# Degree totals, scaled-support hand-off to the tensor engine, and column-block prefetch order in the blocked GNN kernel

A Trainium2 kernel in raw Bass, reviewed for correctness before it was run.

## The reference

~~~python
import numpy as np
import jax
import jax.numpy as jnp
def _softmax(x, axis=-1):
    return jax.nn.softmax(x, axis=axis)
def _gelu(x):
    return jax.nn.gelu(x, approximate=True)
def _silu(x):
    return jax.nn.silu(x)
def _sigmoid(x):
    return jax.nn.sigmoid(x)
def _layernorm(x, axis=-1, eps=1e-05):
    m = jnp.mean(x, axis=axis, keepdims=True)
    v = jnp.var(x, axis=axis, keepdims=True)
    return (x - m) / jnp.sqrt(v + eps)
def _scatter_add(tgt, idx, src, axis=0):
    return tgt.at[idx].add(src)
def _segment_sum(src, seg, n):
    return jax.ops.segment_sum(src, seg, n)
kernel_name = 'mk_adj_preln_d1_adj_r2_d2340b'
def setup_inputs(seed: int=0):
    np.random.seed(seed)
    _w = jnp.asarray
    def _rec_inputs():
        import jax
        import jax.numpy as jnp
        _gk = jax.random.key(seed)
        x = -0.0005207 + 1.001 * jax.random.normal(jax.random.fold_in(_gk, 1), (8192, 128), jnp.float32)
        _a = jax.random.bernoulli(jax.random.fold_in(_gk, 2), 0.000244141, (8192, 8192))
        _a = jnp.logical_or(_a, jnp.swapaxes(_a, -1, -2))
        _a = jnp.logical_or(_a, jnp.eye(8192, dtype=bool))
        _af = _a.astype(jnp.float32)
        _af = _af * jax.random.uniform(jax.random.fold_in(_gk, 3), (8192, 8192), jnp.float32, 0.05, 1)
        adj = _af
        return (x, adj)
    x, adj = _rec_inputs()
    def _L0_gnn_setup():
        import jax, jax.numpy as jnp
        import numpy as np
        N = 4096
        D_IN = 128
        D_OUT = 128
        key = jax.random.key(seed)
        k1, k2, k3 = jax.random.split(key, 3)
        x = jax.random.normal(k1, (N, D_IN), dtype=jnp.float32)
        adj = jax.random.uniform(k2, (N, N), dtype=jnp.float32)
        W = jax.random.normal(k3, (D_OUT, D_IN), dtype=jnp.float32) * (1.0 / np.sqrt(D_IN))
        return {'x': x, 'adj': adj, 'W': W}
    _L0_gnn_all = _L0_gnn_setup()
    _L0_gnn_in = {k: v for k, v in _L0_gnn_all.items() if k in ('W',)}
    del _L0_gnn_all
    return {'x': x, 'adj': adj, 'L0_gnn_W': _L0_gnn_in['W']}
def reference(x, adj, L0_gnn_W):
    import jax
    import jax.numpy as jnp
    def _L0_gnn_ref(x, adj, W):
        import jax, jax.numpy as jnp
        import numpy as np
        N = 4096
        D_IN = 128
        D_OUT = 128
        A_hat = adj + jnp.eye(adj.shape[0], dtype=adj.dtype)
        d_inv_sqrt = jnp.sum(A_hat, axis=1) ** (-0.5)
        A_norm = d_inv_sqrt[:, None] * A_hat * d_inv_sqrt[None, :]
        support = x @ W.T
        out = A_norm @ support
        return jax.nn.relu(out)
    h = jnp.maximum(_layernorm(x, axis=-1), 0.0)
    x = x + _L0_gnn_ref(h, adj, L0_gnn_W)
    return x
_drawn_inputs = setup_inputs
def setup_inputs(seed=0):
    import zlib
    import numpy as np
    out = dict(_drawn_inputs(seed))
    spreads = {}
    factors = {}
    for name, (base, spread) in spreads.items():
        noise = np.random.default_rng([zlib.crc32(name.encode()), seed]).standard_normal(out[name].shape)
        drawn = base * np.exp(spread * noise) if base else spread * noise
        out[name] = jnp.asarray(drawn.astype(out[name].dtype))
    for name, factor in factors.items():
        out[name] = (out[name] * factor).astype(out[name].dtype)
    return out
~~~

## The kernel before

This version passed the check below.

~~~python
import concourse.bass as bass
from concourse import mybir
from contextlib import ExitStack
F32 = mybir.dt.float32
F32R = mybir.dt.float32r
ALU = mybir.AluOpType
ACT = mybir.ActivationFunctionType
AX = mybir.AxisListType
def gnn_kernel(nc: bass.Bass, x: bass.AP, adj: bass.AP, w: bass.AP, out: bass.AP):
    P = 128
    N, D = x.shape
    G = 512
    NB = N // G
    R = G // P
    NT = N // P
    VU = 4
    GROUPS = NB // VU
    KEPT = 2
    XC = 4
    TX = NT // XC
    EPS = 1e-5
    CHAIN_X = 6
    CHAIN_D = 1 + R
    adj_v = adj.rearrange("(i r p) j -> i p r j", r=R, p=P)
    x_v = x.rearrange("(t p) f -> p t f", p=P)
    out_v = out.rearrange("(t p) f -> p t f", p=P)
    ctx = ExitStack()
    with ctx:
        def sb(name, shape, dt=F32):
            return ctx.enter_context(nc.sbuf_tensor(name, shape, dt))
        def pb(name, shape):
            return ctx.enter_context(nc.psum_tensor(name, shape, F32))
        def sem(name):
            return ctx.enter_context(nc.semaphore(name))
        ident = sb("ident", [P, P])
        w_sb = sb("w_sb", [D, D])
        wT = sb("wT", [D, D])
        support = sb("support", [P, NT, D])
        acc = sb("acc", [D, N])
        col = [sb(f"col{i}", [P, R, G]) for i in range(VU)]
        row = [sb(f"row{i}", [P, R, G]) for i in range(VU)]
        hi = [sb(f"hi{i}", [P, 2 * G], F32R) for i in range(4)]
        lo = [sb(f"lo{i}", [P, 2 * G], F32R) for i in range(2)]
        diag = sb("diag", [P, R, G])
        above = [sb(f"above{i}", [P, R, G]) for i in range(2)]
        s_hi = [sb(f"s_hi{i}", [P, R, D], F32R) for i in range(2)]
        s_lo = [sb(f"s_lo{i}", [P, R, D], F32R) for i in range(2)]
        part = sb("part", [P, NT, NB])
        total = sb("total", [P, R])
        power = sb("power", [P, TX])
        empty, dve_empty = sb("empty", [P, VU]), sb("dve_empty", [P, VU])
        root = sb("root", [P, R])
        dinv = sb("dinv", [P, NT])
        stats = sb("stats", [P, NT, 6])
        mean = sb("mean", [P, NT])
        gap = sb("gap", [P, NT])
        var = sb("var", [P, NT])
        rstd = sb("rstd", [P, NT])
        shift = sb("shift", [P, NT])
        h = [sb(f"h{i}", [P, R, D]) for i in range(2)]
        hT = [sb(f"hT{i}", [D, R * P]) for i in range(2)]
        unread = [h[0].rearrange("p r d -> p (r d)"), h[1].rearrange("p r d -> p (r d)"), hT[0], hT[1]]
        side_unread = [[sb(f"side_unread{i}", [P, G])[:] for i in range(2)]]
        fin = [row[0][:, i, :] for i in range(2)]
        y = [row[0][:, 2 + i, :].rearrange("p (r d) -> p r d", d=D) for i in range(2)]
        xin = [row[3][:, i, :].rearrange("p (r d) -> p r d", d=D) for i in range(2)]
        o = [row[3][:, 2 + i, :].rearrange("p (r d) -> p r d", d=D) for i in range(2)]
        tp = [pb(f"tp{i}", [P, 2 * G]) for i in range(2)]
        prod = [pb(f"prod{i}", [P, G]) for i in range(2)]
        pre = [pb(f"pre{i}", [P, G]) for i in range(2)]
        side_unread.append([b[:] for b in pre])
        hT_bank, sup_bank = (pre[0], prod[0]), (pre[1], prod[1])
        ld_w, ident_ok, wT_ps, wT_ok = sem("ld_w"), sem("ident_ok"), sem("wT_ps"), sem("wT_ok")
        ld_x = [sem(f"ld_x{i}") for i in range(XC)]
        ld_col = [sem(f"ld_col{i}") for i in range(VU)]
        ld_diag, ld_above = sem("ld_diag"), [sem(f"ld_above{i}") for i in range(2)]
        ld_row = [sem(f"ld_row{i}") for i in range(VU)]
        stats_chain, stats_ok = sem("stats_chain"), sem("stats_ok")
        var_ok, rstd_ok, total_ok, root_ok = sem("var_ok"), sem("rstd_ok"), sem("total_ok"), sem("root_ok")
        h_ok, hT_ps, hT_ok, sup_ps, sup_ok = sem("h_ok"), sem("hT_ps"), sem("hT_ok"), sem("sup_ps"), sem("sup_ok")
        dve_row_done = sem("dve_row_done")
        row_done = sem("row_done")
        tp_done, hi_done, lo_done = sem("tp_done"), sem("hi_done"), sem("lo_done")
        used = sem("used")
        bank_free = sem("bank_free")
        degree_chain, s_ready = sem("degree_chain"), sem("s_ready")
        fin_ok, back_done, t_ok, y_ok, o_ok = sem("fin_ok"), sem("back_done"), sem("t_ok"), sem("y_ok"), sem("o_ok")
        ld_xin = [sem(f"ld_xin{i}") for i in range(2)]
        st_out = [sem(f"st_out{i}") for i in range(2)]
        passed = {e: sem(f"passed_{e}") for e in ("sp", "act", "dve", "pool")}
        block = ctx.enter_context(nc.Block())
        def stand(eng, name):
            eng.sem_inc(passed[name], 1)
        def later(k, par, g, c):
            g, c = g + (c + 1) // VU, (c + 1) % VU
            return (k + 1, 1 - par, 0, c) if isinstance(g, int) and g == GROUPS else (k, par, g, c)
        def is_last(k):
            return isinstance(k, int) and k == NB - 1
        def target(k, g, c):
            s = g * VU + c
            if isinstance(s, int) and s < KEPT:
                return (k - s) & (NB - 1) if isinstance(k, int) else (k + NB - s) & (NB - 1)
            return (k + 1 + s - KEPT) & (NB - 1)
        def within(value, least, most):
            return value if isinstance(value, int) else value.with_bounds(min_val=least, max_val=most)
        def leaving(n):
            return NB - 1 - n if isinstance(n, int) and n < KEPT else n - KEPT
        def either(eng, condition, then, otherwise):
            if isinstance(condition, bool):
                chosen = then if condition else otherwise
                if chosen is not None:
                    chosen()
                return
            with eng.If(condition):
                then()
            if otherwise is not None:
                with eng.Else():
                    otherwise()
        def summed(k, g, c):
            s = g * VU + c
            if is_last(k) or (isinstance(s, int) and s < KEPT):
                return False
            return s < NB - 1 - k + KEPT
        ROWS = NB - 1 - KEPT
        assert all(s * n * 5 >> 6 <= s and (s + 1) * n * 5 // 64 - s * n * 5 // 64 <= 1 and ROWS * n * 5 >> 6 == n
                   for n in range(ROWS + 1) for s in range(ROWS))
        def streamed(k, s):
            return (s * (ROWS - k) * 5) >> 6
        def in_row_stream(k, s):
            if (isinstance(k, int) and k >= ROWS) or (isinstance(s, int) and s >= ROWS):
                return False
            return streamed(k, s) < streamed(k, s + 1)
        def stream_block(k, s):
            return within(k + 1 + KEPT + streamed(k, s), 1 + KEPT, NB - 1)
        def groups(eng, body):
            def step(k, par):
                body(k, par, 0, False)
                with eng.Fori(1, GROUPS - 1) as g:
                    body(k, par, g, False)
                body(k, par, GROUPS - 1, True)
            with eng.Fori(0, NB // 2 - 1) as k2:
                for par in range(2):
                    step(k2 * 2 + par, par)
            step(NB - 2, 0)
            for g in range(GROUPS):
                body(NB - 1, 1, g, g == GROUPS - 1)
        assert KEPT * 2 == VU
        def visited(par, g, c):
            if isinstance(g, int) and g == 0 and c < KEPT:
                return diag if c == 0 else above[1 - par]
            return col[(KEPT * par + c - KEPT) % VU]
        def wait_visited(eng, k, par, g, c):
            if isinstance(g, int) and g == 0 and c < KEPT:
                if c == 0:
                    eng.wait_ge(ld_diag, 16 * (k + 1))
                else:
                    eng.wait_ge(ld_above[1 - par], 8 * (k - par) + 16)
            else:
                before = 16 // VU * (NB - KEPT) * (k - par)
                eng.wait_ge(ld_col[(KEPT * par + c - KEPT) % VU],
                            before + 16 * (g + 1 + ((NB - KEPT) * par + c - KEPT) // VU))
        def first_block(g, c):
            return (diag, above[0])[c] if isinstance(g, int) and g == 0 and c < KEPT else row[c]
        def wait_first(eng, g, c):
            if isinstance(g, int) and g == 0 and c < KEPT:
                eng.wait_ge((ld_diag, ld_above[0])[c], 16)
            else:
                eng.wait_ge(ld_row[c], 16 * (g if c < KEPT else g + 1))
        SIDE = {NB - 3: 0, NB - 2: 1}
        def side_block(k, par, s):
            if not isinstance(s, int) or s not in SIDE or is_last(k) or (s == NB - 2 and isinstance(k, int) and k == NB - 2):
                return None
            if s == NB - 3:
                return diag, k + 1, ld_diag, 16 * (k + 2)
            return above[1 - par], within(k + 2, 2, NB - 1), ld_above[1 - par], 8 * (k - par) + 32
        @block.sync
        def _(sp):
            def load(buffer, i, j, ready):
                sp.dma_start(buffer[:], adj_v[bass.ds(i, 1), :, :, bass.ds(j * G, G)]
                             .rearrange("a p r c -> (a p) r c")).then_inc(ready, 16)
            sp.dma_start(w_sb[:], w).then_inc(ld_w, 16)
            assert XC == VU
            for q in range(XC):
                sp.dma_start(support[:, q * TX:(q + 1) * TX, :], x_v[:, q * TX:(q + 1) * TX, :]).then_inc(ld_x[q], 16)
                if q == 0:
                    load(diag, 0, 0, ld_diag)
                elif q == 1:
                    load(above[0], 0, 1, ld_above[0])
                else:
                    load(row[q], 0, q, ld_row[q])
            for c in range(2):
                load(row[c], 0, VU + c, ld_row[c])
            for c in range(2, VU):
                sp.wait_ge(row_done, c + 1)
                sp.wait_ge(dve_row_done, c + 1)
                load(row[c], 0, VU + c, ld_row[c])
            with sp.Fori(2, GROUPS) as g:
                for c in range(VU):
                    sp.wait_ge(row_done, (g - 1) * VU + c + 1)
                    sp.wait_ge(dve_row_done, (g - 1) * VU + c + 1)
                    stand(sp, "sp")
                    load(row[c], 0, g * VU + c, ld_row[c])
            load(above[1], NB - 1, 0, ld_above[1])
            def step(k, par):
                for s in range(NB):
                    g, c = divmod(s, VU)
                    v = k * NB + s
                    if s >= KEPT:
                        if s >= KEPT + VU or not isinstance(k, int) or k > 0:
                            sp.wait_ge(lo_done, 2 * (v - VU - (0 if s >= KEPT + VU else KEPT)) + 2)
                            stand(sp, "sp")
                        n = (KEPT * par + s - KEPT) % VU
                        load(col[n], target(k, g, c), k, ld_col[n])
                    if is_last(k):
                        continue
                    if s == NB - 3:
                        load(diag, k + 1, k + 1, ld_diag)
                    if s == NB - 2 and not (isinstance(k, int) and k == NB - 2):
                        load(above[1 - par], within(k + 1, 1, NB - 2), within(k + 2, 2, NB - 1), ld_above[1 - par])
                    back = 2 * VU if 0 < s < VU and not (isinstance(k, int) and k == 0) else VU
                    sp.wait_ge(dve_row_done, v + NB - back + 1)
                    sp.wait_ge(row_done, v + NB - back + 1)
                    stand(sp, "sp")
                    either(sp, in_row_stream(k, s),
                           lambda: load(row[c], within(k + 1, 1, NB - 1), stream_block(k, s), ld_row[c]),
                           lambda: sp.sem_inc(ld_row[c], 16))
            step(0, 0)
            with sp.Fori(0, NB // 2 - 2) as k2:
                step(k2 * 2 + 1, 1)
                step(k2 * 2 + 2, 0)
            for k in range(NB - 3, NB):
                step(k, k % 2)
        @block.gpsimd
        def _(pool):
            nc.gpsimd.memset(ident[:], 0.0).then_inc(ident_ok, 1)
            pool.wait_ge(ident_ok, 1)
            nc.gpsimd.affine_select(out=ident[:], in_=ident[:], compare_op=ALU.not_equal, fill=1.0, base=0,
                                    pattern=[[-1, P]], channel_multiplier=1).then_inc(ident_ok, 1)
            nc.gpsimd.memset(power[:], -0.5).then_inc(ident_ok, 1)
            for n in range(2):
                nc.gpsimd.memset(acc[:, n * (N // 2):(n + 1) * (N // 2)], 0.0).then_inc(bank_free, 1)
            pool.wait_ge(ident_ok, 3)
            for q in range(XC):
                pool.wait_ge(var_ok, q + 1)
                ts = slice(q * TX, (q + 1) * TX)
                nc.gpsimd.tensor_tensor(rstd[:, ts], var[:, ts], power[:], ALU.pow).then_inc(rstd_ok, 1)
                pool.wait_ge(rstd_ok, q + 1)
                nc.gpsimd.tensor_tensor(shift[:, ts], mean[:, ts], rstd[:, ts], ALU.mult).then_inc(stats_ok, 1)
            with pool.Fori(0, NB) as k:
                pool.wait_ge(total_ok, k + 1)
                stand(pool, "pool")
                nc.gpsimd.tensor_tensor(root[:], total[:], power[:, :R], ALU.pow).then_inc(root_ok, 1)
            def load_xin(i, c):
                pool.dma_start(xin[c], x_v[:, bass.ds(i * R, R), :]).then_inc(ld_xin[c], 16)
            def finish(m, c):
                n = 2 * m + c
                i = leaving(n)
                pool.wait_ge(ld_xin[c], 16 * (m + 1))
                if not isinstance(m, int):
                    pool.wait_ge(st_out[c], 16 * m)
                pool.wait_ge(y_ok, n + 1)
                nc.gpsimd.tensor_tensor(o[c], y[c], xin[c], ALU.add).then_inc(o_ok, 1)
                pool.wait_ge(o_ok, n + 1)
                stand(pool, "pool")
                pool.dma_start(out_v[:, bass.ds(i * R, R), :], o[c]).then_inc(st_out[c], 16)
            pool.wait_ge(row_done, NB * NB)
            pool.wait_ge(dve_row_done, NB * NB)
            for c in range(2):
                load_xin(leaving(c), c)
            for c in range(2):
                finish(0, c)
                load_xin(leaving(2 + c), c)
            with pool.Fori(1, NB // 2 - 1) as m:
                for c in range(2):
                    finish(m, c)
                    load_xin(leaving(2 * m + 2 + c), c)
            m = NB // 2 - 1
            for c in range(2):
                pool.wait_ge(st_out[c], 16 * m)
                finish(m, c)
            for c in range(2):
                pool.wait_ge(st_out[c], 16 * NB // 2)
        @block.tensor
        def _(pe):
            pe.sem_inc(used, 4)
            pe.wait_ge(ident_ok, 2)
            pe.wait_ge(ld_w, 16)
            nc.tensor.transpose(prod[0][:, :D], w_sb[:], ident[:]).then_inc(wT_ps, 1)
            def h_transpose(b, c):
                pe.wait_ge(h_ok, R * (b + 1))
                for r in range(R):
                    ins = nc.tensor.transpose(hT_bank[c][:, r * P:(r + 1) * P], h[c][:, r, :], ident[:])
                ins.then_inc(hT_ps, 1)
            def h_product(b, c):
                pe.wait_ge(hT_ok, b + 1)
                for r in range(R):
                    ins = nc.tensor.matmul(sup_bank[c][:, r * D:(r + 1) * D], hT[c][:, r * P:(r + 1) * P], wT[:],
                                           start=True, stop=True)
                ins.then_inc(sup_ps, 1)
            pe.wait_ge(wT_ok, 1)
            h_transpose(0, 0)
            h_transpose(1, 1)
            h_product(0, 0)
            h_transpose(2, 0)
            h_product(1, 1)
            with pe.Fori(1, NB // 2 - 1) as m:
                for c in range(2):
                    b = 2 * m + c
                    h_transpose(b + 1, 1 - c)
                    pe.wait_ge(sup_ok, b - 1)
                    h_product(b, c)
            h_transpose(NB - 1, 1)
            for b in (NB - 2, NB - 1):
                pe.wait_ge(sup_ok, b - 1)
                h_product(b, b % 2)
            def transposes(k, par, g, c, half):
                if half == 0:
                    wait_visited(pe, k, par, g, c)
                for jj in range(2):
                    j = 2 * half + jj
                    for r in range(R):
                        ins = nc.tensor.transpose(tp[half][:, jj * G + r * P:jj * G + (r + 1) * P],
                                                  visited(par, g, c)[:, r, j * P:(j + 1) * P], ident[:])
                ins.then_inc(tp_done, 1)
            def rows_back(n):
                c = n % 2
                pe.wait_ge(fin_ok, n + 1)
                if n >= 2:
                    pe.wait_ge(t_ok, n - 1)
                for r in range(R):
                    ins = nc.tensor.transpose(pre[c][:, r * D:(r + 1) * D], fin[c][:, r * P:(r + 1) * P], ident[:])
                ins.then_inc(back_done, 1)
            pe.wait_ge(row_done, 1)
            transposes(0, 0, 0, 0, 0)
            transposes(0, 0, 0, 0, 1)
            def body(k, par, g, step_end):
                end = is_last(k) and step_end
                for c in range(VU):
                    v = k * NB + g * VU + c
                    for half in range(2):
                        pe.wait_ge(lo_done, 2 * v + half + 1)
                        if not (end and c == VU - 1):
                            transposes(*later(k, par, g, c), half)
                        if half == 0:
                            if is_last(k) and g * VU + c >= 2:
                                pe.wait_ge(fin_ok, g * VU + c - 1)
                            else:
                                pe.wait_ge(bank_free, v + 1)
                            if c == 0:
                                pe.wait_ge(s_ready, k + 1)
                        at_hi, at_lo = hi[(2 * c + half) % 4], lo[half]
                        for jj in range(2):
                            j = 2 * half + jj
                            at = slice(jj * G, (jj + 1) * G)
                            for n, (s, m) in enumerate(((s_hi, at_hi), (s_lo, at_hi), (s_hi, at_lo))):
                                ins = nc.tensor.matmul(prod[c % 2][:], s[par][:, j, :], m[:, at],
                                                       start=(j == 0 and n == 0), stop=(j == R - 1 and n == 2))
                        ins.then_inc(used, 1)
                        if is_last(k) and half == 0 and v > NB * (NB - 1):
                            rows_back(g * VU + c - 1)
            groups(pe, body)
            rows_back(NB - 1)
        @block.scalar
        def _(act):
            def row_sums(i, j, block):
                for r in range(1, R):
                    ins = nc.scalar.activation(block[:, r, :], block[:, r, :], ACT.Copy,
                                               accum_out=part[:, bass.ds(i * R + r, 1), bass.ds(j, 1)]
                                               .rearrange("p a b -> p (a b)"))
                return ins
            def layernorm(b, c):
                act.wait_ge(stats_ok, b // (TX // R) + 1)
                for r in range(R):
                    t = b * R + r
                    nc.scalar.activation(h[c][:, r, :], support[:, bass.ds(t, 1), :].rearrange("p a f -> p (a f)"),
                                         ACT.Relu, bias=shift[:, bass.ds(t, 1)],
                                         scale=rstd[:, bass.ds(t, 1)]).then_inc(h_ok, 1)
            def first_sums(g, c):
                wait_first(act, g, c)
                block = first_block(g, c)
                for r in range(R // 2, R):
                    ins = nc.scalar.activation(block[:, r, :], block[:, r, :], ACT.Copy,
                                               accum_out=part[:, r, bass.ds(g * VU + c, 1)])
                ins.then_inc(row_done, 1)
            first_sums(0, 0)
            first_sums(0, 1)
            layernorm(0, 0)
            first_sums(0, 2)
            layernorm(1, 1)
            first_sums(0, 3)
            with act.Fori(1, GROUPS) as g:
                for c in range(VU):
                    b = g * VU + c - 2
                    act.wait_ge(hT_ps, b - 1)
                    layernorm(b, c % 2)
                    first_sums(g, c)
            for b in range(NB - 2, NB):
                act.wait_ge(hT_ps, b - 1)
                layernorm(b, b % 2)
            def late_half_sums(block, i, j, to):
                for r in range(R // 2, R):
                    nc.scalar.activation(to[r - R // 2], block[:, r, :], ACT.Copy,
                                         accum_out=part[:, bass.ds(i * R + r, 1), bass.ds(j, 1)]
                                         .rearrange("p a b -> p (a b)"))
            def block_sums(k, par, g, c):
                i = target(k, g, c)
                wait_visited(act, k, par, g, c)
                stand(act, "act")
                either(act, summed(k, g, c), lambda: late_half_sums(
                    visited(par, g, c), i, k, [unread[c % 2 * 2][:], unread[c % 2 * 2 + 1][:]]), None)
            def relu(n):
                act.wait_ge(t_ok, n + 1)
                for r in range(R):
                    t = leaving(n) * R + r
                    ins = nc.scalar.activation(y[n % 2][:, r, :], y[n % 2][:, r, :], ACT.Relu,
                                               scale=dinv[:, t:t + 1])
                ins.then_inc(y_ok, 1)
            act.wait_ge(sup_ps, NB)
            def body(k, par, g, step_end):
                end = is_last(k) and step_end
                for c in range(VU):
                    s = g * VU + c
                    v = k * NB + s
                    for half in range(2):
                        q = 2 * v + half
                        act.wait_ge(used, q + 1)
                        act.wait_ge(tp_done, q + 1)
                        nc.scalar.activation(hi[(2 * c + half) % 4][:], tp[half][:], ACT.Copy).then_inc(hi_done, 1)
                        if half == 0:
                            block_sums(k, par, g, c)
                    if is_last(k):
                        if s >= 3:
                            relu(s - 3)
                        continue
                    side = side_block(k, par, s)
                    if side is not None:
                        block, j, ready, count = side
                        act.wait_ge(ready, count)
                        stand(act, "act")
                    act.wait_ge(ld_row[c], 16 * (GROUPS * (k + 1) + g + 1 - (c < KEPT)))
                    stand(act, "act")
                    if side is not None:
                        late_half_sums(block, k + 1, j, side_unread[s % 2])
                    either(act, in_row_stream(k, s),
                           lambda: row_sums(within(k + 1, 1, NB - 1), stream_block(k, s), row[c])
                           .then_inc(row_done, 1),
                           lambda: nc.scalar.activation(empty[:, c:c + 1], power[:, 0:1], ACT.Copy)
                           .then_inc(row_done, 1))
            groups(act, body)
            for i in range(NB - 3, NB):
                relu(i)
        @block.vector
        def _(dve):
            dve.wait_ge(wT_ps, 1)
            nc.vector.tensor_copy(wT[:], prod[0][:, :D]).then_inc(wT_ok, 1)
            def statistics(q):
                ts = slice(q * TX, (q + 1) * TX)
                done = q * CHAIN_X
                dve.wait_ge(ld_x[q], 16)
                for t in range(q * TX, (q + 1) * TX):
                    ins = nc.vector.bn_stats(stats[:, t, :], support[:, t, :])
                ins.then_inc(stats_chain, 1)
                dve.wait_ge(stats_chain, done + 1)
                even, odd = stats[:, ts, 0:3], stats[:, ts, 3:6]
                nc.vector.tensor_tensor(mean[:, ts], even[:, :, 1], odd[:, :, 1], ALU.add).then_inc(stats_chain, 1)
                nc.vector.tensor_tensor(gap[:, ts], even[:, :, 1], odd[:, :, 1], ALU.subtract).then_inc(stats_chain, 1)
                nc.vector.tensor_tensor(var[:, ts], even[:, :, 2], odd[:, :, 2], ALU.add).then_inc(stats_chain, 1)
                dve.wait_ge(stats_chain, done + 3)
                nc.vector.tensor_scalar(mean[:, ts], mean[:, ts], -0.5, None, ALU.mult)
                nc.vector.scalar_tensor_tensor(out=gap[:, ts], in0=gap[:, ts], scalar=D / 4, in1=gap[:, ts],
                                               op0=ALU.mult, op1=ALU.mult).then_inc(stats_chain, 1)
                dve.wait_ge(stats_chain, done + 5)
                nc.vector.tensor_tensor(var[:, ts], var[:, ts], gap[:, ts], ALU.add).then_inc(stats_chain, 1)
                dve.wait_ge(stats_chain, done + CHAIN_X)
                nc.vector.tensor_scalar(var[:, ts], var[:, ts], 1 / D, EPS, ALU.mult, ALU.add).then_inc(var_ok, 1)
            def hT_out(b):
                dve.wait_ge(hT_ps, b + 1)
                nc.vector.tensor_copy(hT[b % 2][:], hT_bank[b % 2][:]).then_inc(hT_ok, 1)
            def support_out(b):
                dve.wait_ge(sup_ps, b + 1)
                nc.vector.tensor_copy(support[:, b * R:(b + 1) * R, :].rearrange("p a f -> p (a f)"),
                                      sup_bank[b % 2][:]).then_inc(sup_ok, 1)
            def first_sums(b):
                wait_first(dve, b // VU, b % VU)
                nc.vector.tensor_reduce(part[:, 0:R // 2, b], first_block(b // VU, b % VU)[:, 0:R // 2, :],
                                        AX.X, ALU.add).then_inc(dve_row_done, 1)
            statistics(0)
            first_sums(0)
            first_sums(1)
            statistics(1)
            for b in range(NB):
                hT_out(b)
                if b > 0:
                    support_out(b - 1)
                if b + 2 < NB:
                    first_sums(b + 2)
                if b in (3, 7):
                    statistics(2 + b // 4)
            support_out(NB - 1)
            def add_totals(i):
                nc.vector.tensor_reduce(total[:], part[:, bass.ds(i * R, R), :], AX.X, ALU.add).then_inc(degree_chain, 1)
                dve.wait_ge(degree_chain, i * CHAIN_D + 1)
                nc.vector.tensor_scalar(total[:], total[:], 1.0, None, ALU.add).then_inc(total_ok, 1)
            def scale_support(i, par):
                dve.wait_ge(root_ok, i + 1)
                nc.vector.tensor_copy(dinv[:, bass.ds(i * R, R)], root[:])
                for r in range(R):
                    nc.vector.tensor_scalar(s_hi[par][:, r, :],
                                            support[:, bass.ds(i * R + r, 1), :].rearrange("p a f -> p (a f)"),
                                            root[:, r:r + 1], None, ALU.mult).then_inc(degree_chain, 1)
                for r in range(R):
                    dve.wait_ge(degree_chain, i * CHAIN_D + 2 + r)
                    ins = nc.vector.scalar_tensor_tensor(
                        out=s_lo[par][:, r, :],
                        in0=support[:, bass.ds(i * R + r, 1), :].rearrange("p a f -> p (a f)"),
                        scalar=root[:, r:r + 1], in1=s_hi[par][:, r, :].bitcast(F32),
                        op0=ALU.mult, op1=ALU.subtract)
                ins.then_inc(s_ready, 1)
            def early_half_sums(block, i, j):
                nc.vector.tensor_reduce(part[:, bass.ds(i * R, R // 2), bass.ds(j, 1)].rearrange("p r a -> p (r a)"),
                                        block[:, 0:R // 2, :], AX.X, ALU.add)
            def block_sums(k, par, g, c):
                i = target(k, g, c)
                wait_visited(dve, k, par, g, c)
                stand(dve, "dve")
                either(dve, summed(k, g, c), lambda: early_half_sums(visited(par, g, c), i, k), None)
            def remainder(k, par, g, c, half):
                q = 2 * (k * NB + g * VU + c) + half
                dve.wait_ge(used, q + 3)
                dve.wait_ge(hi_done, q + 1)
                nc.vector.tensor_tensor(lo[half][:], tp[half][:], hi[(2 * c + half) % 4][:].bitcast(F32),
                                        ALU.subtract).then_inc(lo_done, 1)
            def combine(n):
                c = n % 2
                dve.wait_ge(back_done, n + 1)
                if n >= 2:
                    dve.wait_ge(o_ok, n - 1)
                for r in range(R):
                    t = leaving(n) * R + r
                    ins = nc.vector.scalar_tensor_tensor(
                        out=y[c][:, r, :], in0=support[:, t, :], scalar=dinv[:, t:t + 1],
                        in1=pre[c][:, r * D:(r + 1) * D], op0=ALU.mult, op1=ALU.add)
                ins.then_inc(t_ok, 1)
            def row_sums(k, g, c):
                dve.wait_ge(ld_row[c], 16 * (GROUPS * (k + 1) + g + 1 - (c < KEPT)))
                stand(dve, "dve")
                either(dve, in_row_stream(k, g * VU + c),
                       lambda: nc.vector.tensor_reduce(
                           part[:, bass.ds((k + 1) * R, 1), bass.ds(stream_block(k, g * VU + c), 1)]
                           .rearrange("p r a -> p (r a)"), row[c][:, 0:1, :], AX.X, ALU.add)
                       .then_inc(dve_row_done, 1),
                       lambda: nc.vector.tensor_copy(dve_empty[:, c:c + 1], power[:, 0:1])
                       .then_inc(dve_row_done, 1))
            dve.wait_ge(row_done, NB)
            dve.wait_ge(dve_row_done, NB)
            add_totals(0)
            scale_support(0, 0)
            remainder(0, 0, 0, 0, 0)
            remainder(0, 0, 0, 0, 1)
            dve.wait_ge(ld_above[1], 16)
            nc.vector.tensor_reduce(part[:, (NB - 1) * R:NB * R, 0], above[1][:], AX.X, ALU.add)
            def body(k, par, g, step_end):
                end = is_last(k) and step_end
                for c in range(VU):
                    v = k * NB + g * VU + c
                    step_ends = step_end and not end and c == VU - 1
                    if step_ends:
                        dve.wait_ge(row_done, NB * k + 2 * NB - 1)
                        dve.wait_ge(lo_done, 2 * v + 2)
                        add_totals(k + 1)
                    if not (end and c == VU - 1):
                        following = later(k, par, g, c)
                        remainder(*following, 0)
                        if step_ends:
                            scale_support(k + 1, 1 - par)
                        block_sums(*following)
                        side = side_block(k, par, g * VU + c)
                        if side is not None:
                            block, j, ready, count = side
                            dve.wait_ge(ready, count)
                            early_half_sums(block, k + 1, j)
                        remainder(*following, 1)
                        if not is_last(k):
                            row_sums(k, g, c)
                    i = target(k, g, c)
                    dve.wait_ge(used, 4 + 2 * v + 2)
                    rows = acc[:, bass.ds(i * G, G)]
                    if is_last(k):
                        if g == 0 and c == 0:
                            dve.wait_ge(row_done, NB * NB)
                        nc.vector.tensor_tensor(fin[c % 2], prod[c % 2][:], rows, ALU.add).then_inc(fin_ok, 1)
                        if g * VU + c >= 1:
                            combine(g * VU + c - 1)
                    else:
                        nc.vector.tensor_tensor(rows, prod[c % 2][:], rows, ALU.add).then_inc(bank_free, 1)
            groups(dve, body)
            combine(NB - 1)
_INS = ['x', 'adj', 'L0_gnn_W']
_OUTS = [((8192, 128), 'float32')]
def kernel(**inputs):
    import numpy as _np
    import concourse.bacc as _bacc
    from concourse import mybir as _mybir
    from concourse.bass_utils import run_bass_kernel_spmd as _run
    nc = _bacc.Bacc("TRN2", target_bir_lowering=False, num_devices=1)
    arrays, args = {}, []
    for name in _INS:
        a = _np.ascontiguousarray(inputs[name])
        arrays[f"in_{name}_dram"] = a
        args.append(nc.dram_tensor(f"in_{name}_dram", a.shape, _mybir.dt.from_np(a.dtype), kind="ExternalInput").ap())
    for i, (shape, dtype) in enumerate(_OUTS):
        dt = _mybir.dt.from_np(_np.dtype(dtype))
        args.append(nc.dram_tensor(f"out_{i}_dram", shape, dt, kind="ExternalOutput").ap())
    gnn_kernel(nc, *args)
    r = _run(nc, [arrays], core_ids=[0])
    got = tuple(r.results[0][f"out_{i}_dram"] for i in range(len(_OUTS)))
    return got[0]
~~~

## The change

The change shortens the serial section at each step boundary and issues column blocks earlier. The identity's 1.0 becomes a constant extra column of `part`, so one `tensor_reduce` yields the degree. `s_hi` and `s_lo` are produced in pairs, and each tile is published on `s_ready`, so the tensor engine can begin on tile 0 while later tiles are still being scaled. On the sync queue, the column block for visit s+1 is requested before the row block of visit s.

~~~diff
--- before.py
+++ after.py
@@ -15,13 +15,13 @@
     NT = N // P
     VU = 4
     GROUPS = NB // VU
     KEPT = 2
+    LEAD = 1
     XC = 4
     TX = NT // XC
     EPS = 1e-5
     CHAIN_X = 6
-    CHAIN_D = 1 + R
     adj_v = adj.rearrange("(i r p) j -> i p r j", r=R, p=P)
     x_v = x.rearrange("(t p) f -> p t f", p=P)
     out_v = out.rearrange("(t p) f -> p t f", p=P)
     ctx = ExitStack()
@@ -44,9 +44,9 @@
         diag = sb("diag", [P, R, G])
         above = [sb(f"above{i}", [P, R, G]) for i in range(2)]
         s_hi = [sb(f"s_hi{i}", [P, R, D], F32R) for i in range(2)]
         s_lo = [sb(f"s_lo{i}", [P, R, D], F32R) for i in range(2)]
-        part = sb("part", [P, NT, NB])
+        part = sb("part", [P, NT, NB + 1])
         total = sb("total", [P, R])
         power = sb("power", [P, TX])
         empty, dve_empty = sb("empty", [P, VU]), sb("dve_empty", [P, VU])
         root = sb("root", [P, R])
@@ -82,9 +82,9 @@
         row_done = sem("row_done")
         tp_done, hi_done, lo_done = sem("tp_done"), sem("hi_done"), sem("lo_done")
         used = sem("used")
         bank_free = sem("bank_free")
-        degree_chain, s_ready = sem("degree_chain"), sem("s_ready")
+        hi_scaled, s_ready = sem("hi_scaled"), sem("s_ready")
         fin_ok, back_done, t_ok, y_ok, o_ok = sem("fin_ok"), sem("back_done"), sem("t_ok"), sem("y_ok"), sem("o_ok")
         ld_xin = [sem(f"ld_xin{i}") for i in range(2)]
         st_out = [sem(f"st_out{i}") for i in range(2)]
         passed = {e: sem(f"passed_{e}") for e in ("sp", "act", "dve", "pool")}
@@ -165,13 +165,13 @@
             if isinstance(g, int) and g == 0 and c < KEPT:
                 eng.wait_ge((ld_diag, ld_above[0])[c], 16)
             else:
                 eng.wait_ge(ld_row[c], 16 * (g if c < KEPT else g + 1))
-        SIDE = {NB - 3: 0, NB - 2: 1}
+        SIDE = (NB - 3, NB - 2)
         def side_block(k, par, s):
-            if not isinstance(s, int) or s not in SIDE or is_last(k) or (s == NB - 2 and isinstance(k, int) and k == NB - 2):
+            if not isinstance(s, int) or s not in SIDE or is_last(k) or (s == SIDE[1] and isinstance(k, int) and k == NB - 2):
                 return None
-            if s == NB - 3:
+            if s == SIDE[0]:
                 return diag, k + 1, ld_diag, 16 * (k + 2)
             return above[1 - par], within(k + 2, 2, NB - 1), ld_above[1 - par], 8 * (k - par) + 32
         @block.sync
         def _(sp):
@@ -200,31 +200,34 @@
                     sp.wait_ge(dve_row_done, (g - 1) * VU + c + 1)
                     stand(sp, "sp")
                     load(row[c], 0, g * VU + c, ld_row[c])
             load(above[1], NB - 1, 0, ld_above[1])
+            def column_load(k, par, s):
+                if s >= KEPT + VU or not isinstance(k, int) or k > 0:
+                    sp.wait_ge(lo_done, 2 * (k * NB + s - VU - (0 if s >= KEPT + VU else KEPT)) + 2)
+                    stand(sp, "sp")
+                n = (KEPT * par + s - KEPT) % VU
+                load(col[n], target(k, *divmod(s, VU)), k, ld_col[n])
+            def row_load(k, s):
+                c = s % VU
+                back = 2 * VU if 0 < s < VU and not (isinstance(k, int) and k == 0) else VU
+                sp.wait_ge(dve_row_done, k * NB + s + NB - back + 1)
+                sp.wait_ge(row_done, k * NB + s + NB - back + 1)
+                stand(sp, "sp")
+                either(sp, in_row_stream(k, s),
+                       lambda: load(row[c], within(k + 1, 1, NB - 1), stream_block(k, s), ld_row[c]),
+                       lambda: sp.sem_inc(ld_row[c], 16))
             def step(k, par):
                 for s in range(NB):
-                    g, c = divmod(s, VU)
-                    v = k * NB + s
-                    if s >= KEPT:
-                        if s >= KEPT + VU or not isinstance(k, int) or k > 0:
-                            sp.wait_ge(lo_done, 2 * (v - VU - (0 if s >= KEPT + VU else KEPT)) + 2)
-                            stand(sp, "sp")
-                        n = (KEPT * par + s - KEPT) % VU
-                        load(col[n], target(k, g, c), k, ld_col[n])
+                    for s_col in range(KEPT if s == 0 else s + LEAD, min(s + LEAD + 1, NB)):
+                        column_load(k, par, s_col)
                     if is_last(k):
                         continue
-                    if s == NB - 3:
+                    if s == SIDE[0]:
                         load(diag, k + 1, k + 1, ld_diag)
-                    if s == NB - 2 and not (isinstance(k, int) and k == NB - 2):
+                    if s == SIDE[1] and not (isinstance(k, int) and k == NB - 2):
                         load(above[1 - par], within(k + 1, 1, NB - 2), within(k + 2, 2, NB - 1), ld_above[1 - par])
-                    back = 2 * VU if 0 < s < VU and not (isinstance(k, int) and k == 0) else VU
-                    sp.wait_ge(dve_row_done, v + NB - back + 1)
-                    sp.wait_ge(row_done, v + NB - back + 1)
-                    stand(sp, "sp")
-                    either(sp, in_row_stream(k, s),
-                           lambda: load(row[c], within(k + 1, 1, NB - 1), stream_block(k, s), ld_row[c]),
-                           lambda: sp.sem_inc(ld_row[c], 16))
+                    row_load(k, s)
             step(0, 0)
             with sp.Fori(0, NB // 2 - 2) as k2:
                 step(k2 * 2 + 1, 1)
                 step(k2 * 2 + 2, 0)
@@ -236,8 +239,9 @@
             pool.wait_ge(ident_ok, 1)
             nc.gpsimd.affine_select(out=ident[:], in_=ident[:], compare_op=ALU.not_equal, fill=1.0, base=0,
                                     pattern=[[-1, P]], channel_multiplier=1).then_inc(ident_ok, 1)
             nc.gpsimd.memset(power[:], -0.5).then_inc(ident_ok, 1)
+            nc.gpsimd.memset(part[:, :, NB:], 1.0).then_inc(ident_ok, 1)
             for n in range(2):
                 nc.gpsimd.memset(acc[:, n * (N // 2):(n + 1) * (N // 2)], 0.0).then_inc(bank_free, 1)
             pool.wait_ge(ident_ok, 3)
             for q in range(XC):
@@ -345,14 +349,14 @@
                             if is_last(k) and g * VU + c >= 2:
                                 pe.wait_ge(fin_ok, g * VU + c - 1)
                             else:
                                 pe.wait_ge(bank_free, v + 1)
-                            if c == 0:
-                                pe.wait_ge(s_ready, k + 1)
                         at_hi, at_lo = hi[(2 * c + half) % 4], lo[half]
                         for jj in range(2):
                             j = 2 * half + jj
                             at = slice(jj * G, (jj + 1) * G)
+                            if isinstance(g, int) and g == 0 and c == 0:
+                                pe.wait_ge(s_ready, k * R + j + 1)
                             for n, (s, m) in enumerate(((s_hi, at_hi), (s_lo, at_hi), (s_hi, at_lo))):
                                 ins = nc.tensor.matmul(prod[c % 2][:], s[par][:, j, :], m[:, at],
                                                        start=(j == 0 and n == 0), stop=(j == R - 1 and n == 2))
                         ins.then_inc(used, 1)
@@ -497,26 +501,23 @@
                 if b in (3, 7):
                     statistics(2 + b // 4)
             support_out(NB - 1)
             def add_totals(i):
-                nc.vector.tensor_reduce(total[:], part[:, bass.ds(i * R, R), :], AX.X, ALU.add).then_inc(degree_chain, 1)
-                dve.wait_ge(degree_chain, i * CHAIN_D + 1)
-                nc.vector.tensor_scalar(total[:], total[:], 1.0, None, ALU.add).then_inc(total_ok, 1)
+                nc.vector.tensor_reduce(total[:], part[:, bass.ds(i * R, R), :], AX.X, ALU.add).then_inc(total_ok, 1)
             def scale_support(i, par):
                 dve.wait_ge(root_ok, i + 1)
+                def tile(r):
+                    return support[:, bass.ds(i * R + r, 1), :].rearrange("p a f -> p (a f)")
+                for pair in range(0, R, 2):
+                    for r in (pair, pair + 1):
+                        nc.vector.tensor_scalar(s_hi[par][:, r, :], tile(r), root[:, r:r + 1], None,
+                                                ALU.mult).then_inc(hi_scaled, 1)
+                    for r in (pair, pair + 1):
+                        dve.wait_ge(hi_scaled, i * R + r + 1)
+                        nc.vector.scalar_tensor_tensor(out=s_lo[par][:, r, :], in0=tile(r), scalar=root[:, r:r + 1],
+                                                       in1=s_hi[par][:, r, :].bitcast(F32),
+                                                       op0=ALU.mult, op1=ALU.subtract).then_inc(s_ready, 1)
                 nc.vector.tensor_copy(dinv[:, bass.ds(i * R, R)], root[:])
-                for r in range(R):
-                    nc.vector.tensor_scalar(s_hi[par][:, r, :],
-                                            support[:, bass.ds(i * R + r, 1), :].rearrange("p a f -> p (a f)"),
-                                            root[:, r:r + 1], None, ALU.mult).then_inc(degree_chain, 1)
-                for r in range(R):
-                    dve.wait_ge(degree_chain, i * CHAIN_D + 2 + r)
-                    ins = nc.vector.scalar_tensor_tensor(
-                        out=s_lo[par][:, r, :],
-                        in0=support[:, bass.ds(i * R + r, 1), :].rearrange("p a f -> p (a f)"),
-                        scalar=root[:, r:r + 1], in1=s_hi[par][:, r, :].bitcast(F32),
-                        op0=ALU.mult, op1=ALU.subtract)
-                ins.then_inc(s_ready, 1)
             def early_half_sums(block, i, j):
                 nc.vector.tensor_reduce(part[:, bass.ds(i * R, R // 2), bass.ds(j, 1)].rearrange("p r a -> p (r a)"),
                                         block[:, 0:R // 2, :], AX.X, ALU.add)
             def block_sums(k, par, g, c):
@@ -550,8 +551,9 @@
                            .rearrange("p r a -> p (r a)"), row[c][:, 0:1, :], AX.X, ALU.add)
                        .then_inc(dve_row_done, 1),
                        lambda: nc.vector.tensor_copy(dve_empty[:, c:c + 1], power[:, 0:1])
                        .then_inc(dve_row_done, 1))
+            dve.wait_ge(ident_ok, 4)
             dve.wait_ge(row_done, NB)
             dve.wait_ge(dve_row_done, NB)
             add_totals(0)
             scale_support(0, 0)
~~~

## The check

The check is the build for the chip, then a run in the instruction-level simulator with its race detector on. The run must end, and the outputs must be finite and agree with the reference within bounds. The ways it can end:

A. it passes
B. a data race: two accesses to the same memory (SBUF, PSUM or DRAM) that nothing orders, a PSUM bank conflict among them
C. a semaphore race: a wait that different increments can meet, or an increment or clear that is not ordered with a wait and can change what the wait sees
D. deadlock or hang: instructions wait on each other for ever, whether the build finds the cycle, the simulator stops, or the run times out
E. NaN or inf turns up in an output or on the way
F. wrong values: finite, but they differ from the reference by more than the check allows
G. a read of memory that was never written or still holds another tile's data, or an access out of bounds
H. the build refuses the kernel: no space, an operand or instruction that the hardware rules do not allow, or a check of the builder such as low-precision accumulation
I. the chip stops the program with an error

## The review, before the run

Constants: NB=16, R=4, VU=4, KEPT=2, GROUPS=4, LEAD=1.

**Column prefetch (SP).** `range(KEPT if s == 0 else s + LEAD, min(s + LEAD + 1, NB))` is empty at s=0. It gives column s+1 for s=1..14 and is empty at s=15. Columns 2..15 are therefore loaded once each in the old order, so the `ld_col` counts in `wait_visited` hold.

- Slot reuse: for s≥6 the wait is `lo_done` of visit v-4. For s=2..5 it is v-6. With par=1, s=2 uses n=2, last used at s=12 of the step before, which is 16k-4 and matches.
- Readers: that `lo_done` covers every reader of the slot. PE transposes come before it, ACT's `block_sums` lies between its two `hi` copies, and DVE's `block_sums` comes before `remainder(..., 1)`. Nothing depended on the row wait that used to come first. At k=0, columns 2..5 go into untouched buffers.
- `diag` and `above` are loaded without a wait of their own. They now follow waits on visits 16k+10 and 16k+11, later than before, while their last readers are visits 16k and 16k+1.

**Deadlock.** Before row (k,s), SP now also waits on `lo_done` for visit 16k+s-3, or 16k+s-5 for the early columns. When DVE stops in `row_sums(k, s)` it has already issued the remainders of visit 16k+s+1. The new wait is satisfied without that row, so there is no cycle. Column s+1, which PE needs in body s, is queued earlier than before.

**`s_ready`.** DVE increments four times per step. PE waits `k * R + j + 1` for j=0..3 at g=0, c=0. The last wait is 64, equal to 16 steps of 4. `s_lo[r]` increments after `s_hi[r]` is complete, so both operands of tile j are ready. Dropping the wait for g≥1 is safe by PE program order. `scale_support(k+1)` does not wait for any matmul of step k+1. It overwrites tiles last read in step k-1, which earlier `used` waits retired.

**`hi_scaled`.** Four increments per call; waits are i*4+1 to i*4+4. Each wait comes after its producer, and the only incrementer is the same in-order engine.

**`total`, `root`, `dinv`.**
- `total` is rewritten only after the previous `root_ok` wait.
- The `dinv` copy is now the last reader of `root`. Pool rewrites `root` after the next `total_ok`, a later DVE completion with `lo_done` waits between. The old kernel already relied on such in-order DVE completion, since `early_half_sums` carries no increment.
- `dinv` is first read in the last step, after `used` waits that depend on later DVE work.

**Extra column of `part`.**
- Pool sets `part[:, :, NB:]` and makes the fourth `ident_ok` increment. DVE waits for 4 before `add_totals(0)`. No sum writes column 16, since j ≤ 15.
- Pool's own wait for 3 still means `power`, because compute increments on one engine arrive in order. PE's wait for 2 with a third increment following was already of this kind.
- Row stride becomes 17. The `(r a)` and `(a b)` rearranges merge only size-1 dimensions, so they remain valid.
- The reduce covers 16 partial sums and 1.0, the same degree as before apart from rounding.

**Second `acc` memset.** DVE at v=1 needs the upper half, and PE at v=1 waits for `bank_free` to reach 2. Pool's `root` follows both memsets, and `root_ok` leads through `s_ready` to PE's first matmul. The first wait of the new scheme keeps that chain.

**Space.** `part` grows by 256 bytes to 4352 per partition. The sum of all tensors is about 209.8 KB against about 213 KB usable, per the Trainium skill's SBUF page. The semaphore count is unchanged.

**PSUM.** The new PE waits fall inside an open group on `prod[0]`. DVE is then scaling or summing in SBUF, reading `tp` in `remainder` or evacuating `prod[1]`, and does not touch `prod[0]`, so that bank is not shared.

**Least trusted place.** The strided memset of `part` is unordered against the first DVE and ACT writes to columns 0..15. The bytes are disjoint (flat 16, 33, … against columns below 16), so only a detector that compares enclosing ranges would object.

Chances: A 88%, B 5%, C 2%, D 2%, E 0.5%, F 1%, G 0.5%, H 1%, I 0%.

Forecast: A.

## The result

The version passed the check.

## Which parts matter

Each of these was run through the same check:

- the change without its part at lines 204 to 240 (from `def step(k, par):`) of the kernel before: deadlocked ("DeadlockException: Deadlock detected! / simulate(): machine quiescent with 6 timeline(s) still parked — deadlock: /   core 0 I-10181: parked on SemWait { wait: SyncWait { sync_type: semaphore, id: 134, ant_name: Some("lo_done"), wait_mode: sem_ge_reg, wait_value: None, wait_reg: Some("PE_tmp_1988") }, receive_overhead_ns: 12 }")

## Why

The version passed, so the build, the run and the race detector accepted these orders. One run with a part left out deadlocked.

**The constant column and its semaphore.** Pool writes column 16 with `nc.gpsimd.memset(part[:, :, NB:], 1.0).then_inc(ident_ok, 1)`, the fourth increment of `ident_ok`. The others are the `ident` memset, `affine_select` and the `power` memset. DVE waits `dve.wait_ge(ident_ok, 4)` before `add_totals(0)`, so the reduce over 17 columns always reads a written 1.0. All the sums write columns up to 15.

The left-out part spans lines 204 to 240. It holds the sync-queue rewrite and also this memset, which is inserted just before line 240. Without the memset `ident_ok` stops at 3.

In code order:
- DVE's wait for 4 stands before `add_totals(0)` and before the first `remainder`, which is the first instruction to increment `lo_done`.
- PE's `pe.wait_ge(lo_done, 2 * v + half + 1)` is in `body`, after the two opening `transposes` calls.

So DVE stays at `ident_ok`, `lo_done` stays at 0, and PE waits for it. The quoted message, a `lo_done` wait with register `PE_tmp_1988`, fits this. It does not print DVE's wait, so that link is an inference from the code. The old sync order with the memset kept was not run, so this run does not show that the prefetch order is needed.

**Column prefetch against the row stream.** Column s+1 is now requested before row (k, s). From column 6 on, its wait is for both remainders of visit 16k+s-3. ACT is the tightest reader of the row: it stops on `ld_row[c]` in its body for visit 16k+s, after making both `hi` copies of that visit. The remainder SP needs is three visits older, so no cycle closes.

By the same count a `LEAD` of 5 would wait for visit 16k+s+1. The `hi` copies of that visit come after ACT's wait for row (k, s), which SP would not yet have issued, and the kernel would hang (not run).

The ranges give columns 2 to 15 once per step, in the old order. The counts in `wait_visited` are therefore unchanged. A range that skipped or repeated one would shift every later count of that slot's `ld_col` semaphore (not run).

**Per-tile hand-off.** `s_ready` rises by four per step. PE waits `k * R + j + 1` for j = 0 to 3 in the first visit, reaching 64 in the last step, which is 16 × 4. The increment is on the `s_lo` instruction, which itself follows `dve.wait_ge(hi_scaled, i * R + r + 1)`, so both operands are complete. An increment on `s_hi` instead would let PE read `s_lo` too early (not run). Dropping the wait for later groups rests on PE's program order.

**`total` and `root`.** `total` is rewritten only after the previous `dve.wait_ge(root_ok, i + 1)`, hence after Pool has read it. `root` is last read by the moved `dinv` copy. Pool rewrites it after the next `total_ok`, a later DVE completion. Before that reduce, `dve.wait_ge(lo_done, 2 * v + 2)` and the `row_done` wait cover the partial sums.

**Numerics.** The reduce adds the same terms as before, with 1.0 taken inside the sum. Only rounding can differ, and the bounds accepted it.

**Not settled.** No run separates the prefetch, the hand-off and the degree change from one another. Whether the change is faster is not shown either.

## On a chip

The pass covers one simulated run. It leaves open the timing on a chip and the orders that rest on one engine finishing its instructions in sequence, such as the `dinv` copy, which carries no increment, finishing before the later `total_ok`. This rests on the code; the Trainium skill's VectorE page warns that a same-engine read after write with no semaphore between can return stale data, and the `hi_scaled` wait supplies one for `s_hi`.

## The review in hindsight

The forecast of A was right. The deciding steps were the counts: four `ident_ok` increments against DVE's wait for 4, four `s_ready` per step reaching 64, columns 2 to 15 loaded once, and the new `lo_done` wait lying several visits behind. The first of these is the pair the deadlocked run most likely breaks.

One real gap is in the deadlock paragraph. It argues from DVE: "When DVE stops in `row_sums(k, s)` it has already issued the remainders of visit 16k+s+1." ACT also stops on `ld_row[c]` for row (k, s), and at that point has made `hi` copies only up to visit 16k+s. DVE cannot finish a remainder without them, so ACT sets the margin. The conclusion survives because the wait reaches only to visit 16k+s-3, but the margin is smaller than the review's sentence suggests.

The least trusted place, the strided memset beside other columns of `part`, drew no complaint from the race detector.

## What to carry to other kernels

When a setup instruction gains a semaphore increment and another engine gains the matching higher wait, count them as one pair. In the run with the part holding the memset left out, the visible symptom was PE parked on `lo_done`, so trace back from the parked wait to the engine that should have raised it. When loads are reordered on one queue, take each wait now placed ahead of a load and check, for every engine that blocks on that load, that whatever the awaited work needs from that engine comes earlier in that engine's program.
